# A change to a kernel

A Trainium2 kernel in raw Bass. Each change is traced through the code before it is run; then its result is given, and at the end why.

## The inputs

From the reference program:

~~~python
kernel_name = 'mk_conv_seq_d2_conv_nchw512_25f242'
~~~

The reference program's inputs, by name, type and shape:

~~~text
x: float32 [8, 512, 32, 32]
L0_conv_gamma: float32 [512]
L0_conv_beta: float32 [512]
L0_conv_w_qkv: float32 [1536, 512]
L0_conv_b_qkv: float32 [1536]
L0_conv_w_proj: float32 [512, 512]
L0_conv_b_proj: float32 [512]
L1_conv_gn_gamma: float32 [512]
L1_conv_gn_beta: float32 [512]
L1_conv_q_w: float32 [512, 512]
L1_conv_q_b: float32 [512]
L1_conv_k_w: float32 [512, 512]
L1_conv_k_b: float32 [512]
L1_conv_v_w: float32 [512, 512]
L1_conv_v_b: float32 [512]
L1_conv_proj_w: float32 [512, 512]
L1_conv_proj_b: float32 [512]
~~~

## The kernel

This version passes the check below. Parts that the changes do not touch are left out, as marked.

~~~python
from contextlib import ExitStack
import concourse.bass as bass
from concourse import mybir
ALU = mybir.AluOpType
ACT = mybir.ActivationFunctionType
AX = mybir.AxisListType
F32 = mybir.dt.float32
F32R = mybir.dt.float32r
P = 128
B, C, N = 8, 512, 1024
HEADS, GROUPS = 8, 32
HD = C // HEADS
KT = C // P
MT = N // P
HALF = 512
NH = N // HALF
PAIRS = HEADS // 2
BLK = 2 * MT
GRP = HALF // P
SCALE0 = float(HD) ** -0.5
SCALE1 = float(C) ** -0.5
# ... lines 22 to 25 left out
S_POST = S_PRE + (PAIRS - 1) * S_PAIR + BLK + KT
S_BATCH = S_POST + KT + MT // 2 + MT
T_PAIR = 2 * BLK
T_POST = PAIRS * T_PAIR
T_BATCH = T_POST + 2 + 2 * MT
O_GN1 = 4 * PAIRS
# ... lines 32 to 34 left out
M_BATCH = PAIRS * BLK + MT
R_BATCH = 4 * PAIRS + NH
G_BATCH = 4 * PAIRS
E_PRE, E_PAIR = 5, 6
E_K1 = E_PRE + (PAIRS - 1) * E_PAIR + 1
E_V1 = E_K1 + KT
# ... lines 41 to 48 stand in the diff
        def sem(name):
            return ctx.enter_context(nc.semaphore(name))
        def dram(name, shape):
            return nc.dram_tensor(name, shape, F32, kind="Internal").ap()
        WQK_D = dram("wqk_split", [PAIRS + 1, P, 2 * KT * 2 * P])
        WV_D = dram("wv_split", [P, 2 * KT * C])
        WP_D = dram("wp_split", [PAIRS, P, 2 * C])
        M1_D = dram("m1_split", [P, 2 * KT * C])
# ... lines 57 to 63 stand in the diff
        pb_hi = at("pb_hi", [P, MT, HALF], 0, F32R)
# ... lines 65 to 72 stand in the diff
        vp = sb("vp", [P, MT, 4 * HD], F32R)
        wqk = sb("wqk", [P, 2, KT, 2 * P], F32R)
        wp = sb("wp", [P, 2, C], F32R)
        trow = sb("trow", [P, N])
        tw = sb("tw", [P, 2, KT, P], F32R)
        otmp = sb("otmp", [P, HALF])
        osum = sb("osum", [P, HALF])
# ... lines 80 to 86 stand in the diff
        bst = sb("bst", [P, KT, NH, 6])
        mv = sb("mv", [P, KT, 2])
        gs = sb("gs", [P, 8, KT])
        expo = sb("expo", [P, KT])
        nmax = sb("nmax", [P, 4])
        rmax = sb("rmax", [P, 4])
        pspare = sb("pspare", [P, 4])
        spare = sb("spare", [P, 8])
        rsum = sb("rsum", [P, 2, GRP])
        rinv = sb("rinv", [P, 2, GRP])
        rb = sb("rb", [P, 2, HALF])
        sps = [ctx.enter_context(nc.psum_tensor(f"sps{i}", [P, N], F32)) for i in range(2)]
        tps = [ctx.enter_context(nc.psum_tensor(f"tps{i}", [P, HALF], F32)) for i in range(2)]
        ops = [ctx.enter_context(nc.psum_tensor(f"ops{i}", [P, HALF], F32)) for i in range(2)]
        BQ0, BK0, BV0, BP0, G0, BE0, BQ1, BK1, BV1, BP1, G1, BE1 = range(12)
        KB1, TWC, BO0, BO1 = range(4)
        ptv = pt[:].rearrange("p (l m n) -> p l m n", l=2, m=MT)
        wbig = [pt[:, i * 2 * KT * C:(i + 1) * 2 * KT * C].rearrange("p (l k n) -> p l k n", l=2, k=KT)
                for i in range(2)]
        pts = [[ptv[:, 0], ptv[:, 1]], [pb_hi[:], pb_lo[:]]]
        vpx = vp[:].rearrange("p m (x d) -> p m x d", x=4)
        v32x = v32[:].rearrange("p m (q e d) -> p m q e d", q=PAIRS, e=2)
        wqkf = wqk[:].rearrange("p l k n -> p (l k n)").bitcast(F32)
        wpf = wp[:].rearrange("p l n -> p (l n)").bitcast(F32)
        wvf = pt[:, 0:2 * KT * C].bitcast(F32)
# ... lines 112 to 115 left out
        s_free = [sem("s_free0"), sem("s_free1")]
        t_ready = [sem("t_ready0"), sem("t_ready1")]
        t_done = sem("t_done")
        hi_done = sem("hi_done")
        o_ready = [sem("o_ready0"), sem("o_ready1")]
        o_done = sem("o_done")
# ... lines 122 to 127 left out
        rb_free = sem("rb_free")
        o3_hi = sem("o3_hi")
        o_hi = sem("o_hi")
        o_split = sem("o_split")
# ... lines 132 to 139 left out
        gn_coef = sem("gn_coef")
        gn_val = sem("gn_val")
        gn_hi = sem("gn_hi")
        gn_lo = sem("gn_lo")
        x_in = sem("x_in")
        y_set = sem("y_set")
        wqk_in = sem("wqk_in")
        wp_in = sem("wp_in")
        wv_in = sem("wv_in")
# ... lines 149 to 158 stand in the diff
        def s_unit(b, u):
            return u % 2, b * (S_BATCH // 2) + u // 2
        def s_pair(b, p, j):
            return j % 2, b * (S_BATCH // 2) + p * (S_PAIR // 2) + (S_PRE + j) // 2
        def o_unit(b, u):
            return u % 2, b * (O_BATCH // 2) + 1 + u // 2
# ... lines 165 to 219 stand in the diff
                sp.dma_start(R_D[slot].rearrange("g p -> p g"), rinv[:, slot, :],
                             allow_slow_non_contiguous=True).then_inc(r_mid, 16)
                sp.wait_ge(r_mid, 16 * (c + 1))
                src = R_D[slot].rearrange("g p -> (g p)").rearrange("(a n) -> a n", a=1)
                sp.dma_start(rb[:, slot, :], src.broadcast_to([P, HALF])).then_inc(r_in, 16)
            def after_qk(k_unit, q_unit, weights):
                sp.wait_ge(s_free[k_unit[0]], k_unit[1] + 2)
                for t in range(2, 6):
                    a, z = own[t % 2], other[t % 2]
                    sp.dma_start(kq[z, t, :].bitcast(F32), kq[a, t, :].bitcast(F32)).then_inc(k_dup, 16)
                sp.wait_ge(s_ready[q_unit[0]], q_unit[1] + 1)
                sp.dma_start(wqkf, weights).then_inc(wqk_in, 16)
# ... lines 232 to 237 stand in the diff
                    after_qk(s_pair(b, p, BLK), s_pair(b, p, BLK + 1), WQK_D[p + 2])
                    proj = s_pair(b, p, BLK + 1 + KT)
                    sp.wait_ge(s_ready[proj[0]], proj[1] + 1)
                    sp.dma_start(wpf, WP_D[p + 1]).then_inc(wp_in, 16)
                for g in range(4):
                    spread_inverse(b * R_BATCH + 4 * (PAIRS - 1) + g, g % 2)
                pv = o_unit(b, O_GN1 - 2)
                sp.wait_ge(o_ready[pv[0]], pv[1] + 1)
                sp.dma_start(pt[:, 0:2 * KT * C].bitcast(F32), M1_D).then_inc(m_in, 16)
                sp.dma_start(pt[:, 2 * KT * C:].bitcast(F32), M2_D).then_inc(m_in, 16)
# ... lines 248 to 250 left out
                sp.dma_start(xin[:], x[bass.ds(following, 1)].rearrange("b p k n -> (b p) k n")).then_inc(x_in, 16)
                proj = s_unit(b, S_POST - 1)
                sp.wait_ge(s_ready[proj[0]], proj[1] + 1)
                sp.dma_start(wpf, WP_D[0]).then_inc(wp_in, 16)
                for h in range(NH):
                    spread_inverse(b * R_BATCH + 4 * PAIRS + h, h)
                    for c in range(KT):
                        if h == NH - 1 and c == KT - 1:
                            bank, n = o_unit(b, O_BATCH - 1)
                            sp.wait_ge(o_ready[bank], n + 1)
                            sp.dma_start(wvf, WV_D).then_inc(wv_in, 16)
                        sp.wait_ge(o_done, o_count(b, O_PV1 + h * KT + c))
                        cols = slice(h * HALF, (h + 1) * HALF)
                        sp.dma_start(out[b, :, c, cols], y[:, c, cols]).then_inc(y_out, 16)
# ... lines 265 to 307 stand in the diff
            def split_mm(dst, left, right):
                n = len(left)
                for k in range(n):
                    for i, (a, w) in enumerate(((0, 0), (0, 1), (1, 0))):
                        ins = mm(dst, left[k][a], right[k][w], start=k == 0 and i == 0,
                                 stop=k == n - 1 and i == 2)
                return ins
            def cut(t, lo, hi):
                return [[t[:, l, k, lo:hi] for l in range(2)] for k in range(KT)]
            def gn_matmul(b, which, u, i):
                bank, n = o_unit(b, u + i)
                pe.wait_ge(o_done, o_count(b, u + i) - 2)
                pe.wait_ge(gn_stat, b * (2 * (KT + 1)) + which * (KT + 1) + KT + i)
                src = mv[:, :, 0] if i == 0 else gs[:, 1, :]
                mm(ops[bank][:, 0:KT], gm[:], src, start=True, stop=True).then_inc(o_ready[bank], 1)
            def two_halves(unit, left, right, arrival=None):
                dst = s_take(unit)
                for k in range(KT):
                    if arrival is not None:
                        pe.wait_ge(gn_lo, arrival + k + 1)
                    for h in range(2):
                        for i, (a, w) in enumerate(((0, 0), (0, 1), (1, 0))):
                            last = mm(dst[:, h * HALF:(h + 1) * HALF], left(h, k, a), right(h, k, w),
                                      start=k == 0 and i == 0, stop=k == KT - 1 and i == 2)
                last.then_inc(s_ready[unit[0]], 1)
# ... lines 333 to 339 left out
            def scores0(unit, i):
                head, m = i // MT, i % MT
                dst = s_take(unit)
                for h in range(NH):
                    for l in range(2):
                        last = mm(dst[:, h * HALF:(h + 1) * HALF], kq[:, head, m * P:(m + 1) * P],
                                  kq[:, 2 + 2 * l + head, h * HALF:(h + 1) * HALF], start=l == 0, stop=l == 1)
                last.then_inc(s_ready[unit[0]], 1)
            def transposes(t, unit, i):
                pe.wait_ge(s_free[unit[0]], unit[1] + 2)
                for h in range(2):
                    pe.wait_ge(t_done, t + h + 1)
                    for j in range(4):
                        last = nc.tensor.transpose(tps[h][:, j * P:(j + 1) * P],
                                                   pr[:, i % 2, (4 * h + j) * P:(4 * h + j + 1) * P], idn[:])
                    last.then_inc(t_ready[h], 1)
            def pv0(b, p, g, tiles):
                if tiles[0] == 0:
                    if g % 2 == 0:
                        pe.wait_ge(vp_done, b * HEADS + p * 2 + (g // 2 + 1))
                    pe.wait_ge(o_done, b * O_BATCH + p * 4 + (2 + g + 1))
                    pe.wait_ge(t_done, b * T_BATCH + p * T_PAIR + (2 * GRP * (g + 1) + 2))
                head = g // 2
                for m in tiles:
                    for l in range(2):
                        last = mm(ops[g % 2][:], vp[:, m, head * P:(head + 1) * P], pts[g % 2][l][:, m, :],
                                  start=m == 0 and l == 0, stop=m == MT - 1 and l == 1)
                if tiles[-1] == MT - 1:
                    last.then_inc(o_ready[g % 2], 1)
            def projection(b, p, h, units):
                pe.wait_ge(o_split, b * G_BATCH + p * 4 + (h + 3 + 1))
                for j, unit in enumerate(units):
                    dst = s_take(unit)
                    for c in range(2):
                        t = 2 * j + c
                        last = split_mm(dst[:, c * HALF:(c + 1) * HALF],
                                        [[wp[:, l, t * P:(t + 1) * P] for l in range(2)]],
                                        [[kq[:, 6 + l, h * HALF:(h + 1) * HALF] for l in range(2)]])
                    last.then_inc(s_ready[unit[0]], 1)
            def pair(b, p, unit_of, more):
                pe.wait_ge(k_dup, b * (64 * PAIRS) + p * 64 + 64)
                scores0(unit_of(0), 0)
                scores0(unit_of(1), 1)
                for i in range(BLK):
                    if i + 2 < BLK:
                        scores0(unit_of(i + 2), i + 2)
                    transposes(b * T_BATCH + p * T_PAIR + 2 * i, unit_of(i), i)
                    if i >= GRP:
                        shares = (0, 3, 6, 8, 8) if i >= BLK - GRP else (0, 2, 4, 6, 8)
                        if shares[i % GRP] < shares[i % GRP + 1]:
# ... lines 390 to 396 stand in the diff
                pv0(b, p, 3, range(MT))
# ... lines 398 to 407 stand in the diff
                v_units(b, 2, wbig[0])
                with pe.Fori(0, PAIRS - 1) as p:
                    pair(b, p, lambda j: s_pair(b, p, j), True)
                pair(b, PAIRS - 1, lambda j: s_unit(b, S_PRE + (PAIRS - 1) * S_PAIR + j), False)
# ... lines 412 to 414 left out
                for c in range(KT):
                    channel_unit(s_unit(b, S_POST + c), wbig[0], c * P, b * (2 * KT) + KT if c == 0 else None)
                for h in range(NH):
                    pe.wait_ge(t_done, b * T_BATCH + (T_POST + h + 1))
                    split_mm(tps[h][:], cut(tw, 0, P), cut(xn, h * HALF, (h + 1) * HALF)).then_inc(t_ready[h], 1)
                v_units(b, S_POST + KT, wbig[1])
                def scores1(i):
                    unit = s_unit(b, S_POST + KT + MT // 2 + i)
                    dst = s_take(unit)
                    for h in range(NH):
                        last = split_mm(dst[:, h * HALF:(h + 1) * HALF], cut(xn, i * P, (i + 1) * P),
                                        [[kq[:, l * KT + k, h * HALF:(h + 1) * HALF] for l in range(2)]
                                         for k in range(KT)])
                    last.then_inc(s_ready[unit[0]], 1)
                def pv1(h):
                    pe.wait_ge(t_done, b * T_BATCH + (T_POST + 2 + 2 * GRP * (h + 1) + 2))
                    for c in range(KT):
                        bank, n = o_unit(b, O_PV1 + h * KT + c)
                        pe.wait_ge(o_done, o_count(b, O_PV1 + h * KT + c) - 2)
# ... lines 434 to 449 left out
        def _(act):
            def hi_of(dst, src, bias, sem, scale=1.0):
                nc.scalar.activation(dst, src, ACT.Identity, bias=bias, scale=scale).then_inc(sem, 1)
            def group_norm(b, src, which):
                act.wait_ge(gn_coef, b * 2 + (which + 1))
                for k in range(KT):
                    hi_of(xn[:, 0, k, :], src[:, k, :], gs[:, 3, k:k + 1], gn_hi, gs[:, 6, k:k + 1])
# ... lines 457 to 459 left out
            def exp(i, m, unit, free):
# ... lines 461 to 463 left out
                nc.scalar.activation(pr[:, i % 2, :], sps[unit[0]][:], ACT.Exp, bias=nmax[:, i % 4:i % 4 + 1],
                                     accum_out=rsum[:, i // GRP % 2, i % GRP:i % GRP + 1]).then_inc(s_free[unit[0]], 1)
            def p_hi(t, i, buf):
                for h in range(2):
                    act.wait_ge(t_ready[h], t + 1)
                    dst = pts[buf][0][:, 4 * h:4 * h + 4, i % GRP * P:(i % GRP + 1) * P]
                    nc.scalar.activation(dst, tps[h][:].rearrange("p (m n) -> p m n", m=4),
                                         ACT.Identity, bias=0.0).then_inc(hi_done, 1)
            def move(b, p, g):
                e = g // 2
                act.wait_ge(o_ready[g % 2], b * (O_BATCH // 2) + p * 2 + (1 + g // 2 + 1))
                act.wait_ge(o_done, b * O_BATCH + p * 4 + (2 + g + 2))
                nc.scalar.activation(otmp[own[e], :], ops[g % 2][other[e], :], ACT.Identity,
                                     bias=0.0).then_inc(o_moved, 1)
            def v_hi(p, e):
                src = v32x[:, :, p, e] if isinstance(p, int) else v32[:, :, bass.ds(p * 2 * HD + e * HD, HD)]
                nc.scalar.activation(vpx[:, :, 3 * e, :], src, ACT.Identity, bias=0.0).then_inc(ev_hi, 1)
            def qk_hi(unit, slot, col, p):
                src = filled(unit)
                for e in range(2):
                    bias = vec[own[e], col, p:p + 1] if isinstance(p, int) else vec[own[e], col, bass.ds(p, 1)]
                    hi_of(kq[own[e], slot + e, :], src[own[e], :], bias, ev_hi)
            def pair(b, p, unit_of, more):
# ... lines 487 to 490 left out
                for i in range(BLK):
# ... lines 492 to 498 left out
                    p_hi(tn + i, i, g % 2)
# ... lines 500 to 506 left out
                    qk_hi(unit_of(BLK), 2, BK0, p + 1)
                    qk_hi(unit_of(BLK + 1), 0, BQ0, p + 1)
                    v_hi(p + 1, 0)
                move(b, p, 3)
# ... lines 511 to 518 stand in the diff
                for u in range(MT // 2):
                    unit = s_unit(b, 2 + u)
                    src = filled(unit)
                    nc.scalar.activation(v32[:, 2 * u:2 * u + 2, :], src[:].rearrange("p (m c) -> p m c", m=2),
                                         ACT.Identity, bias=0.0).then_inc(s_free[unit[0]], 1)
                    if u == 0:
# ... lines 525 to 530 stand in the diff
                v_hi(0, 0)
                with act.Fori(0, PAIRS - 1) as p:
                    pair(b, p, lambda j: s_pair(b, p, j), True)
                pair(b, PAIRS - 1, lambda j: s_unit(b, S_PRE + (PAIRS - 1) * S_PAIR + j), False)
                group_norm(b, y, 1)
                for c in range(KT):
                    hi_of(kq[:, c, :], filled(s_unit(b, S_POST + c))[:], der[:, KB1, c:c + 1], ev_hi)
                for u in range(MT // 2):
                    src = filled(s_unit(b, S_POST + KT + u))
                    nc.scalar.activation(v[:, 2 * u:2 * u + 2, 0:C], src[:].rearrange("p (m c) -> p m c", m=2),
                                         ACT.Identity, bias=0.0).then_inc(ev_hi, 1)
                first = S_POST + KT + MT // 2
                tn = b * (T_BATCH // 2) + (T_POST // 2 + 1)
                m = b * M_BATCH + PAIRS * BLK
                exp(0, m, s_unit(b, first), None)
                exp(1, m + 1, s_unit(b, first + 1), None)
                for i in range(MT):
# ... lines 548 to 550 left out
                    p_hi(tn + i, i, 0)
                    if i + 2 < MT:
                        exp(i + 2, m + i + 2, s_unit(b, first + i + 2), tn + i + 1)
                group_norm(b, xin, 2)
        @block.vector
        def _(dve):
# ... lines 557 to 605 stand in the diff
            def gn_stats(src, k, h):
                op.bn_stats(bst[:, k, h, :], src[:, k, h * HALF:(h + 1) * HALF]).then_inc(gn_step, 1)
            def gn_mean(b, which):
                dve.wait_ge(gn_step, b * (2 * GN_STEPS) + (which * GN_STEPS + NH * KT))
                op.memset(spare[:, 6:7], 0.0)
                for k in range(KT):
                    op.bn_aggr(mv[:, k, :], bst[:, k, :, :].rearrange("p h s -> p (h s)")).then_inc(gn_stat, 1)
            def gn_deviation(b, which, u):
# ... lines 614 to 617 left out
                op.tensor_tensor(gs[:, 0, :], mv[:, :, 0], ops[bank][:, 0:KT], ALU.subtract).then_inc(gn_step, 1)
                op.tensor_copy(gs[:, 2, :], ops[bank][:, 0:KT]).then_inc(o_done, 1)
                dve.wait_ge(gn_step, step0 + 1)
                op.tensor_tensor(gs[:, 4, :], gs[:, 0, :], gs[:, 0, :], ALU.mult).then_inc(gn_step, 1)
                dve.wait_ge(gn_step, step0 + 2)
                op.tensor_tensor(gs[:, 1, :], gs[:, 4, :], mv[:, :, 1], ALU.add).then_inc(gn_stat, 1)
            def gn_variance(b, u, eps):
                bank, n = o_unit(b, u + 1)
                dve.wait_ge(o_ready[bank], n + 1)
                op.tensor_scalar(gs[:, 5, :], ops[bank][:, 0:KT], eps, None, ALU.add).then_inc(o_done, 1)
            def gn_coefficients(b, which, u, gamma, beta):
                step0 = b * (2 * GN_STEPS) + (which * GN_STEPS + NH * KT)
                dve.wait_ge(gn_pow, b * 2 + (which + 1))
                op.tensor_tensor(gs[:, 6, :], gs[:, 7, :], vec[:, gamma, :], ALU.mult).then_inc(gn_step, 1)
                dve.wait_ge(o_done, o_count(b, u))
                dve.wait_ge(gn_step, step0 + 3)
                op.tensor_tensor(gs[:, 4, :], gs[:, 2, :], gs[:, 6, :], ALU.mult).then_inc(gn_step, 1)
                dve.wait_ge(gn_step, step0 + 4)
                op.tensor_tensor(gs[:, 3, :], vec[:, beta, :], gs[:, 4, :], ALU.subtract).then_inc(gn_coef, 1)
                dve.wait_ge(gn_coef, b * 2 + (which + 1))
            def gn_apply(b, which, src, k):
                done = b * (2 * KT) + (which * KT + k)
                if k >= 2:
                    dve.wait_ge(gn_lo, done - 1)
                op.tensor_scalar(pr[:, k % 2, :], src[:, k, :], gs[:, 6, k:k + 1], gs[:, 3, k:k + 1],
                                 ALU.mult, ALU.add).then_inc(gn_val, 1)
                dve.wait_ge(gn_val, done + 1)
                dve.wait_ge(gn_hi, done + 1)
                op.tensor_tensor(xn[:, 1, k, :], pr[:, k % 2, :], xn[:, 0, k, :].bitcast(F32),
                                 ALU.subtract).then_inc(gn_lo, 1)
            def lo_of(dst, src, bias, hi, sem):
                op.scalar_tensor_tensor(out=dst, in0=src, scalar=bias, in1=hi.bitcast(F32), op0=ALU.add,
                                        op1=ALU.subtract).then_inc(sem, 1)
# ... lines 651 to 673 left out
            def p_lo_part(m, i, buf):
                for h in range(2):
                    dve.wait_ge(hi_done, m * 2 + h + 1)
                    cols = slice(i % GRP * P, (i % GRP + 1) * P)
                    hi, lo = (t[:, 4 * h:4 * h + 4, cols] for t in pts[buf])
                    op.tensor_tensor(lo, tps[h][:].rearrange("p (m n) -> p m n", m=4), hi.bitcast(F32),
                                     ALU.subtract).then_inc(t_done, 1)
            def inverse(unit, i, sent=None):
                if sent is not None:
                    dve.wait_ge(r_mid, sent)
                dve.wait_ge(s_free[unit[0]], unit[1] + 2)
                slot = i // GRP % 2
                op.reciprocal(rinv[:, slot, :], rsum[:, slot, :]).then_inc(inv_done, 1)
            def joined(b, p, g):
# ... lines 688 to 690 left out
                dve.wait_ge(o_split, c + 1)
                op.tensor_tensor(osum[own[e], :], ops[g % 2][own[e], :], otmp[own[e], :], ALU.add).then_inc(o_done, 1)
            def add_projection(h, j, unit, last):
                cols = slice(h * HALF, (h + 1) * HALF)
                src = filled(unit)
                two = y[:, 2 * j:2 * j + 2, cols]
                op.tensor_tensor(two, src[:].rearrange("p (c n) -> p c n", c=2), two, ALU.add).then_inc(s_free[unit[0]], 1)
                if last:
                    dve.wait_ge(s_free[unit[0]], unit[1] + 2)
                    for c in range(2):
                        gn_stats(y, 2 * j + c, h)
            def pair(b, p, unit_of, more):
# ... lines 703 to 718 left out
                at = BLK
                if more:
# ... lines 721 to 724 left out
                    at += 2
                dve.wait_ge(y_set, b * KT + KT)
                joined(b, p, 3)
                w, cols = own[1], slice(HALF, 2 * HALF)
                dve.wait_ge(o_done, b * O_BATCH + p * 4 + (2 + 3 + 3))
                dve.wait_ge(r_in, b * (16 * R_BATCH) + p * 64 + 64)
                op.tensor_tensor(osum[w, :], osum[w, :], rb[w, 1, :], ALU.mult).then_inc(rb_free, 1)
                add_projection(0, 0, unit_of(at), not more)
                dve.wait_ge(rb_free, b * R_BATCH + p * 4 + (3 + 3))
                dve.wait_ge(o3_hi, b * PAIRS + p + 1)
                op.tensor_tensor(kq[w, 7, cols], osum[w, :], kq[w, 6, cols].bitcast(F32), ALU.subtract).then_inc(o_split, 1)
                add_projection(0, 1, unit_of(at + 1), not more)
                add_projection(1, 0, unit_of(at + 2), not more)
                add_projection(1, 1, unit_of(at + 3), not more)
            dve.wait_ge(x_in, 16)
            for k in range(KT):
# ... lines 741 to 751 stand in the diff
                v_lo(b * E_BATCH + 4, 0, 0)
                with dve.Fori(0, PAIRS - 1) as p:
                    pair(b, p, lambda j: s_pair(b, p, j), True)
                pair(b, PAIRS - 1, lambda j: s_unit(b, S_PRE + (PAIRS - 1) * S_PAIR + j), False)
                gn_mean(b, 1)
# ... lines 757 to 761 left out
                for c in range(KT):
# ... lines 763 to 765 left out
                    lo_of(kq[:, KT + c, :], src[:], der[:, KB1, c:c + 1], kq[:, c, :], s_free[unit[0]])
                for h in range(NH):
                    dve.wait_ge(t_ready[h], b * (T_BATCH // 2) + (T_POST // 2 + 1))
                    op.tensor_scalar(trow[:, h * HALF:(h + 1) * HALF], tps[h][:], t0[:], None, ALU.add).then_inc(t_done, 1)
                for u in range(MT // 2):
# ... lines 771 to 773 left out
                    op.tensor_tensor(v[:, 2 * u:2 * u + 2, C:], src[:].rearrange("p (m c) -> p m c", m=2),
                                     v[:, 2 * u:2 * u + 2, 0:C].bitcast(F32), ALU.subtract).then_inc(s_free[unit[0]], 1)
                dve.wait_ge(t_done, b * T_BATCH + (T_POST + 2 + 2))
                m = b * M_BATCH + PAIRS * BLK
                def row_max1(i):
# ... lines 779 to 785 left out
                    op.tensor_scalar(nmax[:, i % 4:i % 4 + 1], rmax[:, i % 4:i % 4 + 1], -1.0, None,
                                     ALU.mult).then_inc(maxed, 1)
                def residual(h, c):
                    if c == 0:
                        dve.wait_ge(r_in, b * (16 * R_BATCH) + 16 * (4 * PAIRS + h + 1))
                    u = O_PV1 + h * KT + c
                    bank, n = o_unit(b, u)
                    cols = slice(h * HALF, (h + 1) * HALF)
                    dve.wait_ge(o_ready[bank], n + 1)
                    op.tensor_tensor(osum[:], ops[bank][:], rb[:, h, :], ALU.mult).then_inc(o_scaled, 1)
                    dve.wait_ge(o_scaled, b * (NH * KT) + (h * KT + c + 1))
                    op.scalar_tensor_tensor(out=y[:, c, cols], in0=osum[:], scalar=der[:, BO1, c:c + 1],
                                            in1=y[:, c, cols], op0=ALU.add, op1=ALU.add).then_inc(o_done, 1)
                    dve.wait_ge(o_done, o_count(b, u))
                    if c == KT - 1:
                        op.memset(spare[:, 0:1], 0.0).then_inc(rb_free, 1)
# ... lines 802 to 834 left out
        def _(pool):
            op = nc.gpsimd
            def group_norm(b, u):
                pool.wait_ge(o_done, o_count(b, u + 1))
                op.tensor_tensor(gs[:, 7, :], gs[:, 5, :], expo[:], ALU.pow).then_inc(gn_pow, 1)
            def pair(b, p):
                for g in range(3):
                    c = b * (3 * PAIRS) + p * 3 + g
                    w = own[g // 2]
                    cols = slice(g % 2 * HALF, (g % 2 + 1) * HALF)
                    pool.wait_ge(o_done, b * O_BATCH + p * 4 + (2 + g + 3))
                    pool.wait_ge(r_in, b * (16 * R_BATCH) + p * 64 + 16 * (g + 1))
                    op.tensor_tensor(kq[w, 6, cols], osum[w, :], rb[w, g % 2, :], ALU.mult).then_inc(o_hi, 1)
                    pool.wait_ge(o_hi, c + 1)
                    op.tensor_tensor(osum[w, :], osum[w, :], rb[w, g % 2, :], ALU.mult).then_inc(rb_free, 1)
                    pool.wait_ge(rb_free, b * R_BATCH + p * 4 + (g + 3))
                    op.tensor_tensor(kq[w, 7, cols], osum[w, :], kq[w, 6, cols].bitcast(F32),
                                     ALU.subtract).then_inc(o_split, 1)
            pool.wait_ge(p_one, 2)
            for n, (s, by) in enumerate(((o_split, 1), (rb_free, 1), (rb_free, 1), (y_out, 16))):
                op.memset(pspare[:, n:n + 1], 0.0).then_inc(s, by)
            group_norm(0, -2)
            with pool.Fori(0, B) as b:
                with pool.Fori(0, PAIRS) as p:
                    pair(b, p)
                group_norm(b, O_GN1)
                group_norm(b, O_GN0)
    return nc
def kernel(**inputs):
    import numpy as _np
# ... lines 865 to 867 left out
    def arr(name):
        return _np.asarray(inputs[name])
    def column(a):
        return _np.ascontiguousarray(a.reshape(-1, P).T)
# ... lines 872 to 884 stand in the diff
    for name, a in given.items():
        a = _np.ascontiguousarray(a)
        arrays[f"in_{name}"] = a
        args[name] = nc.dram_tensor(f"in_{name}", a.shape, _mybir.dt.from_np(a.dtype), kind="ExternalInput").ap()
    args["out"] = nc.dram_tensor("out_x", (B, P, KT, N), _mybir.dt.float32, kind="ExternalOutput").ap()
    attention_blocks(nc, **args)
    r = _run(nc, [arrays], core_ids=[0])
    got = r.results[0]["out_x"]
    return _np.ascontiguousarray(got.transpose(0, 2, 1, 3)).reshape(B, C, 32, 32)
~~~

## The check

Each version is built for the chip and then run in the instruction-level simulator with its race detector on. The run must end, and the outputs must be finite and agree with the reference within bounds. A version can fail by a data race, a semaphore race, a deadlock, NaN or inf, wrong values, a read of memory that it has not written, or a refusal by the build. The simulator fills memory that was never written with NaN and refuses most reads of bytes that still belong to an earlier tile. The race detector takes semaphore waits and drains, with what follows from them, as order. Queue order serves between TensorE's matmuls and transposes, except in the row-tile case below; on another engine it does not order a compute instruction's write after an earlier compute instruction's read, whatever the distance. It also counts as data races, when nothing orders them, two engines on one PSUM bank and 32-partition quadrant, reads included; two matmuls from different row tiles of one tiling mode into one bank and quadrant; and two Pool instructions in which different Q7 cores both read or both write the same 16 partitions, the cores being counted from each operand's start partition. A wait on an engine's compute instruction covers its earlier compute instructions. Most reads of SBUF or PSUM bytes last written under another tensor's name are refused, padding included.

## Change 1, to the kernel above

~~~diff
--- before.py
+++ after.py
@@ -41,8 +41,7 @@
 E_BATCH = E_V1 + MT // 2
 GN_STEPS = NH * KT + 4
 assert S_BATCH % 2 == 0 and S_PAIR % 2 == 0 and S_POST % 2 == 0 and T_BATCH % 2 == 0 and O_BATCH % 2 == 0
-def attention_blocks(nc, x, wq0, wk0, wv0, wp0, bq0, bk0, bv0, bp0, g0, be0,
-                     wq1, wk1, wv1, wp1, bq1, bk1, bv1, bp1, g1, be1, ident, gmean, out):
+def attention_blocks(nc, x, wq0, wk0, wv0, wp0, wq1, wk1, wv1, wp1, vectors, ident, gmean, out):
     with ExitStack() as ctx:
         def sb(name, shape, dt=F32):
             return ctx.enter_context(nc.sbuf_tensor(name, shape, dt))
@@ -57,7 +56,7 @@
         M2_D = dram("m2_split", [P, 2 * KT * C])
         R_D = dram("inverse_sums", [2, GRP, P])
         base = (nc.sbuf_base + 31) // 32 * 32
-        sb("arena", [P, 3 * KT * N])
+        sb("arena", [P, 5 * KT * N])
         def at(name, shape, k, dt=F32):
             return nc.alloc_sbuf_tensor_at(name, shape, dt, offset=base + 4 * k)
         xin = at("xin", [P, KT, N], 0)
@@ -65,8 +64,9 @@
         v = at("v", [P, MT, 2 * C], KT * N, F32R)
         v32 = at("v32", [P, MT, C], KT * N)
         pb_lo = at("pb_lo", [P, MT, HALF], 2 * KT * N, F32R)
+        xn = at("xn", [P, 2, KT, N], 3 * KT * N, F32R)
+        w_raw = at("w_raw", [P, 4, KT, C], 3 * KT * N)
         y = sb("y", [P, KT, N])
-        xn = sb("xn", [P, 2, KT, N], F32R)
         kq = sb("kq", [P, 8, N], F32R)
         pt = sb("pt", [P, 2 * MT * HALF], F32R)
         pr = sb("pr", [P, 2, N])
@@ -80,7 +80,7 @@
         idn = sb("idn", [P, P])
         gm = sb("gm", [P, P])
         ones = sb("ones", [P, P])
-        vec = sb("vec", [P, 14, KT])
+        vec = sb("vec", [P, 12, KT])
         der = sb("der", [P, 4, KT])
         bb = sb("bb", [P, KT])
         t0 = sb("t0", [P, 1])
@@ -149,10 +149,12 @@
         m_in = sem("m_in")
         y_out = sem("y_out")
         c_in = sem("c_in")
-        p_in = [sem("p_in0"), sem("p_in1")]
-        p_hi = sem("p_hi")
-        p_lo = sem("p_lo")
-        p_out = [sem("p_out0"), sem("p_out1")]
+        WQ0, WK0, WV0, WP0, M1, M2 = range(6)
+        w_in = [sem(f"{n}_in") for n in ("wq0", "wk0", "wv0", "wp0", "wk1_wq1", "wv1_wp1")]
+        w_hi = [sem(f"{n}_hi") for n in ("wq0", "wk0", "wv0", "wp0", "m1", "m2")]
+        w_lo = [sem(f"{n}_lo") for n in ("wq0", "wk0", "wv0", "wp0", "m1", "m2")]
+        qk_out = sem("qk_out")
+        w_out = sem("w_out")
         p_mm = sem("p_mm")
         p_vec = sem("p_vec")
         p_one = sem("p_one")
@@ -165,55 +167,61 @@
         def o_count(b, u):
             return b * O_BATCH + 2 + u + 1 + 2
         block = ctx.enter_context(nc.Block())
-        WQ0, M1, WK0, M2, WV0, WP0 = range(6)
-        stages = [(wq0,), (wk1, wq1), (wk0,), (wv1, wp1), (wv0,), (wp0,)]
-        loaded = [16 * sum(len(w) for w in stages[n % 2:n + 1:2]) for n in range(len(stages))]
-        stores = [2 * k for k in (PAIRS + 1, 1, PAIRS + 1, 1, 1, PAIRS)]
-        stored = [16 * sum(stores[n % 2:n + 1:2]) for n in range(len(stages))]
-        part = [slice(n % 2 * C, (n % 2 + 1) * C) for n in range(len(stages))]
-        wa = v32[:].rearrange("p m c -> p (m c)").rearrange("p (k n) -> p k n", k=KT)
-        wb = y[:]
+        def halves(t):
+            return [t[:, :, h * C:(h + 1) * C] for h in range(2)]
+        def split_place(t):
+            return t.rearrange("p (l k n) -> p l k n", l=2, k=KT)
+        wk1_raw, wq1_raw = halves(y[:])
+        wv1_raw, wp1_raw = halves(v32[:].rearrange("p m c -> p (m c)").rearrange("p (k n) -> p k n", k=KT))
+        raw = {n: w_raw[:, n] for n in (WQ0, WK0, WV0, WP0)}
+        split = {WQ0: split_place(kq[:, 0:4, :].rearrange("p a n -> p (a n)")),
+                 WK0: split_place(kq[:, 4:8, :].rearrange("p a n -> p (a n)")),
+                 WV0: wbig[0], M1: wbig[1],
+                 WP0: split_place(pb_lo[:].rearrange("p m n -> p (m n)")),
+                 M2: split_place(y[:].bitcast(F32R).rearrange("p k n -> p (k n)"))}
+        scales = {WQ0: SCALE0, M1: SCALE1}
+        QK_OUT, W_OUT = 2 * 16 * (PAIRS + 1), 16 * (PAIRS + 2)
         @block.sync
         def _(sp):
-            for i, a in enumerate((bq0, bk0, bv0, bp0, g0, be0, bq1, bk1, bv1, bp1, g1, be1)):
-                sp.dma_start(vec[:, i, :], a).then_inc(c_in, 16)
-            sp.dma_start(idn[:], ident).then_inc(c_in, 16)
-            sp.dma_start(gm[:], gmean).then_inc(c_in, 16)
+            def load(dst, w, n):
+                sp.dma_start(dst, w.rearrange("(k p) n -> p k n", p=P)).then_inc(w_in[n], 16)
+            load(wk1_raw, wk1, M1)
+            load(wq1_raw, wq1, M1)
+            for dst, a in ((vec, vectors), (idn, ident), (gm, gmean)):
+                sp.dma_start(dst[:], a).then_inc(c_in, 16)
             sp.dma_start(xin[:], x[0]).then_inc(x_in, 16)
-            def load(n):
-                if n >= 2:
-                    sp.wait_ge(p_lo, KT * (n - 1))
-                if n == WP0:
-                    sp.wait_ge(p_mm, 2 + 2 * KT)
-                for dst, w in zip((wa, wb), stages[n]):
-                    sp.dma_start(dst[:, :, part[n]], w.rearrange("(k p) n -> p k n", p=P)).then_inc(p_in[n % 2], 16)
-            load(0)
-            load(1)
-            for n in range(len(stages)):
-                sp.wait_ge(p_lo, KT * (n + 1))
-                for l in range(2):
-                    src = xn[:, l, :, part[n]].bitcast(F32)
-                    done = p_out[n % 2]
-                    if n in (WQ0, WK0):
-                        at_k = int(n == WK0) * P
-                        for p in range(PAIRS + 1):
-                            dst = WQK_D[p].rearrange("p (l k n) -> p l k n", l=2, k=KT)
-                            q = p % PAIRS
-                            sp.dma_start(dst[:, l, :, at_k:at_k + P], src[:, :, q * P:(q + 1) * P]).then_inc(done, 16)
-                    elif n == WP0:
-                        for p in range(PAIRS):
-                            sp.dma_start(WP_D[p].rearrange("p (l n) -> p l n", l=2)[:, l, :],
-                                         src[:, p, :]).then_inc(done, 16)
-                    else:
-                        dst = {WV0: WV_D, M1: M1_D, M2: M2_D}[n]
-                        sp.dma_start(dst.rearrange("p (l k n) -> p l k n", l=2, k=KT)[:, l], src).then_inc(done, 16)
-                if n + 2 < len(stages):
-                    load(n + 2)
+            load(raw[WQ0], wq0, WQ0)
+            load(raw[WK0], wk0, WK0)
+            load(raw[WP0], wp0, WP0)
+            load(wv1_raw, wv1, M2)
+            load(wp1_raw, wp1, M2)
+            load(raw[WV0], wv0, WV0)
+            for n in (WQ0, WK0):
+                sp.wait_ge(w_lo[n], KT)
+                src = split[n].bitcast(F32).rearrange("p l k n -> p (l k) n")
+                cols = slice((n == WK0) * P, (n == WK0) * P + P)
+                sp.dma_start(wqk[:].bitcast(F32).rearrange("p l k n -> p (l k) n")[:, :, cols],
+                             src[:, :, 0:P]).then_inc(wqk_in, 16)
+                for p in range(PAIRS + 1):
+                    dst = WQK_D[p].rearrange("p (a n) -> p a n", a=2 * KT)
+                    q = p % PAIRS
+                    sp.dma_start(dst[:, :, cols], src[:, :, q * P:(q + 1) * P]).then_inc(qk_out, 16)
+            def store_whole(n, dst, sem):
+                sp.dma_start(dst, split[n].bitcast(F32).rearrange("p l k n -> p (l k n)")).then_inc(sem, 16)
+            sp.wait_ge(w_lo[M1], KT)
+            store_whole(M1, M1_D, w_out)
+            sp.wait_ge(w_lo[WP0], KT)
+            src = split[WP0].bitcast(F32)
+            sp.dma_start(wp[:].bitcast(F32), src[:, :, 0, :]).then_inc(wp_in, 16)
+            for p in range(PAIRS):
+                sp.dma_start(WP_D[p].rearrange("p (l n) -> p l n", l=2), src[:, :, p, :]).then_inc(w_out, 16)
+            sp.wait_ge(wv_in, 16)
+            store_whole(WV0, WV_D, w_out)
+            sp.wait_ge(w_lo[M2], KT - 2)
             for i in range(2):
-                sp.wait_ge(p_out[i], stored[-2 + i])
-            sp.dma_start(wvf, WV_D).then_inc(wv_in, 16)
-            sp.dma_start(wqkf, WQK_D[0]).then_inc(wqk_in, 16)
-            sp.dma_start(wpf, WP_D[0]).then_inc(wp_in, 16)
+                sp.wait_ge(s_free[i], 1)
+            store_whole(M2, M2_D, y_out)
+            sp.wait_ge(qk_out, QK_OUT)
             def spread_inverse(c, slot):
                 sp.wait_ge(rb_free, c + 1)
                 sp.wait_ge(inv_done, c + 1)
@@ -232,6 +240,8 @@
             with sp.Fori(0, B) as b:
                 following = sp.snap((b + 1) % B)
                 after_qk(s_unit(b, 0), s_unit(b, 1), WQK_D[1])
+                sp.wait_ge(w_out, W_OUT)
+                sp.wait_ge(y_out, 16)
                 with sp.Fori(0, PAIRS - 1) as p:
                     for g in range(4):
                         spread_inverse(b * R_BATCH + p * 4 + g, g % 2)
@@ -265,43 +275,23 @@
             sp.wait_ge(y_out, 16 + 16 * B * KT * NH)
             sp.wait_ge(wv_in, 16 * (B + 1))
             sp.wait_ge(x_in, 16 * (B + 1))
-            sp.wait_ge(wqk_in, 16 * (B * PAIRS + 1))
+            sp.wait_ge(wqk_in, 16 * (B * PAIRS + 2))
             sp.wait_ge(wp_in, 16 * (B * PAIRS + 1))
         @block.tensor
         def _(pe):
             mm = nc.tensor.matmul
-            def by_vector(dst, w, col, n):
+            def by_vector(dst, w, col):
                 for c in range(KT):
                     for k in range(KT):
-                        ins = mm(dst[:, c:c + 1], w[:, k, part[n]][:, c * P:(c + 1) * P], vec[:, col, k:k + 1],
+                        ins = mm(dst[:, c:c + 1], w[:, k, c * P:(c + 1) * P], vec[:, col, k:k + 1],
                                  start=k == 0, stop=k == KT - 1)
                 return ins
-            def product(n):
+            def product(left, right):
                 for c in range(KT):
                     for k in range(KT):
                         ins = mm(sps[c // 2][:, c % 2 * HALF:(c % 2 + 1) * HALF],
-                                 wa[:, k, part[n]][:, c * P:(c + 1) * P], wb[:, k, part[n]],
-                                 start=k == 0, stop=k == KT - 1)
+                                 left[:, k, c * P:(c + 1) * P], right[:, k, :], start=k == 0, stop=k == KT - 1)
                     ins.then_inc(p_mm, 1)
-            pe.wait_ge(c_in, 16 * 14)
-            pe.wait_ge(p_in[1], loaded[M1])
-            pe.wait_ge(p_vec, 1)
-            pe.wait_ge(p_one, 1)
-            by_vector(ops[1][:, 0:KT], wb, BK1, M1)
-            by_vector(ops[1][:, KT:2 * KT], wa, BQ1, M1)
-            for k in range(KT):
-                last = mm(ops[1][:, 2 * KT:2 * KT + 1], ones[:], bb[:, k:k + 1], start=k == 0, stop=k == KT - 1)
-            last.then_inc(p_mm, 1)
-            product(M1)
-            pe.wait_ge(p_in[1], loaded[M2])
-            by_vector(ops[0], wb, BV1, M2).then_inc(p_mm, 1)
-            pe.wait_ge(p_lo, KT * (M1 + 1))
-            product(M2)
-            pe.wait_ge(p_in[1], loaded[WP0])
-            pe.wait_ge(p_vec, 7 + 2 * KT - 1)
-            by_vector(ops[0], wa, BV0, WP0).then_inc(p_mm, 1)
-            pe.wait_ge(p_lo, KT * len(stages))
-            pe.wait_ge(p_vec, 7 + 2 * KT)
             def s_take(unit):
                 pe.wait_ge(s_free[unit[0]], unit[1] + 1)
                 return sps[unit[0]]
@@ -390,7 +380,7 @@
                             pv0(b, p, i // GRP - 1, range(shares[i % GRP], shares[i % GRP + 1]))
                 at = BLK
                 if more:
-                    pe.wait_ge(wqk_in, b * (16 * PAIRS) + p * 16 + 32)
+                    pe.wait_ge(wqk_in, b * (16 * PAIRS) + p * 16 + 48)
                     channel_unit(unit_of(BLK), wqk, P)
                     channel_unit(unit_of(BLK + 1), wqk, 0)
                     at += 2
@@ -398,10 +388,28 @@
                 pe.wait_ge(wp_in, b * (16 * PAIRS) + p * 16 + 16)
                 projection(b, p, 0, (unit_of(at), unit_of(at + 1)))
                 projection(b, p, 1, (unit_of(at + 2), unit_of(at + 3)))
+            pe.wait_ge(w_in[M1], 32)
+            product(wk1_raw, wq1_raw)
+            pe.wait_ge(c_in, 16 * 3)
             gn_matmul(0, 0, -2, 0)
+            pe.wait_ge(p_vec, 1)
+            pe.wait_ge(p_one, 1)
+            by_vector(tps[0][:, 0:KT], wq1_raw, BK1)
+            by_vector(tps[0][:, KT:2 * KT], wk1_raw, BQ1)
+            for k in range(KT):
+                last = mm(tps[0][:, 2 * KT:2 * KT + 1], ones[:], bb[:, k:k + 1], start=k == 0, stop=k == KT - 1)
+            last.then_inc(p_mm, 1)
             gn_matmul(0, 0, -2, 1)
+            pe.wait_ge(w_in[WP0], 16)
+            by_vector(tps[1][:, 0:KT], raw[WP0], BV0).then_inc(p_mm, 1)
+            pe.wait_ge(w_in[M2], 32)
+            pe.wait_ge(w_lo[M1], KT)
+            product(wv1_raw, wp1_raw)
+            pe.wait_ge(p_vec, 6 + 2 * KT)
+            by_vector(tps[0][:, 0:KT], wp1_raw, BV1).then_inc(p_mm, 1)
             with pe.Fori(0, B) as b:
-                pe.wait_ge(wqk_in, b * (16 * PAIRS) + 16)
+                pe.wait_ge(p_vec, 7 + 2 * KT)
+                pe.wait_ge(wqk_in, b * (16 * PAIRS) + 32)
                 channel_unit(s_unit(b, 0), wqk, P, b * (2 * KT))
                 channel_unit(s_unit(b, 1), wqk, 0)
                 pe.wait_ge(wv_in, b * 16 + 16)
@@ -511,8 +519,23 @@
                 act.wait_ge(rb_free, b * R_BATCH + p * 4 + (3 + 3))
                 cols = slice(HALF, 2 * HALF)
                 nc.scalar.activation(kq[own[1], 6, cols], osum[own[1], :], ACT.Identity, bias=0.0).then_inc(o3_hi, 1)
+            def merged_hi(n, done, k):
+                act.wait_ge(p_mm, done + k + 1)
+                nc.scalar.activation(split[n][:, 0, k, :], sps[k // 2][:, k % 2 * HALF:(k % 2 + 1) * HALF],
+                                     ACT.Identity, bias=0.0, scale=scales.get(n, 1.0)).then_inc(w_hi[n], 1)
+            for k in range(KT):
+                if k == 0:
+                    act.wait_ge(c_in, 16 * 3)
+                merged_hi(M1, 0, k)
             act.wait_ge(x_in, 16)
-            group_norm(0, xin, 0)
+            act.wait_ge(gn_coef, 1)
+            for k in range(KT):
+                hi_of(xn[:, 0, k, :], xin[:, k, :], gs[:, 3, k:k + 1], gn_hi, gs[:, 6, k:k + 1])
+                if k % 2 == 1:
+                    merged_hi(M2, KT + 2, k - 1)
+                    merged_hi(M2, KT + 2, k)
+            act.wait_ge(qk_out, QK_OUT)
+            act.wait_ge(wqk_in, 32)
             with act.Fori(0, B) as b:
                 qk_hi(s_unit(b, 0), 2, BK0, 0)
                 qk_hi(s_unit(b, 1), 0, BQ0, 0)
@@ -525,6 +548,8 @@
                         act.wait_ge(y_out, b * (16 * KT * NH) + 16)
                     nc.scalar.activation(y[:, u, :], xin[:, u, :], ACT.Identity,
                                          bias=der[:, BO0, u:u + 1]).then_inc(y_set, 1)
+                act.wait_ge(w_out, W_OUT)
+                act.wait_ge(wp_in, 16)
                 for u in range(S_PRE - 2, S_PRE):
                     unit = s_unit(b, u)
                     act.wait_ge(s_free[unit[0]], unit[1] + 2)
@@ -557,49 +582,43 @@
             op = nc.vector
             op.memset(ones[:], 1.0).then_inc(p_one, 1)
             op.memset(expo[:], -0.5).then_inc(p_one, 1)
-            for n, s in enumerate((s_free[0], s_free[1], t_done, t_done, o_done, o_done)):
+            for n, s in enumerate((t_done, t_done, o_done, o_done)):
                 op.memset(spare[:, n:n + 1], 0.0).then_inc(s, 1)
-            dve.wait_ge(c_in, 16 * 14)
+            dve.wait_ge(c_in, 16 * 3)
             dve.wait_ge(p_one, 2)
             op.tensor_tensor(bb[:], vec[:, BQ1, :], vec[:, BK1, :], ALU.mult).then_inc(p_vec, 1)
             op.tensor_scalar(vec[:, BQ0, :], vec[:, BQ0, :], SCALE0, None, ALU.mult).then_inc(p_vec, 1)
-            for n in range(len(stages)):
-                dve.wait_ge(p_in[n % 2], loaded[n])
-                if n >= 2:
-                    dve.wait_ge(p_out[n % 2], stored[n - 2])
-                scale = {WQ0: SCALE0, M1: SCALE1}.get(n, 1.0)
-                if n == M1:
-                    dve.wait_ge(p_mm, 1)
-                    op.tensor_scalar(der[:, KB1, :], ops[1][:, 0:KT], SCALE1, None, ALU.mult).then_inc(p_vec, 1)
-                    op.tensor_scalar(der[:, TWC, :], ops[1][:, KT:2 * KT], SCALE1, None, ALU.mult).then_inc(p_vec, 1)
-                    op.tensor_scalar(t0[:], ops[1][:, 2 * KT:2 * KT + 1], SCALE1, None, ALU.mult).then_inc(p_vec, 1)
-                    dve.wait_ge(p_vec, 5)
-                    for k in range(KT):
-                        op.tensor_scalar(tw[:, 0, k, :], ones[:], der[:, TWC, k:k + 1], None, ALU.mult).then_inc(p_vec, 1)
-                    dve.wait_ge(p_vec, 5 + KT)
-                    for k in range(KT):
-                        op.scalar_tensor_tensor(out=tw[:, 1, k, :], in0=ones[:], scalar=der[:, TWC, k:k + 1],
-                                                in1=tw[:, 0, k, :].bitcast(F32), op0=ALU.mult,
-                                                op1=ALU.subtract).then_inc(p_vec, 1)
-                if n == M2:
-                    dve.wait_ge(p_mm, 2 + KT)
-                    op.tensor_tensor(der[:, BO1, :], ops[0][:, 0:KT], vec[:, BP1, :], ALU.add).then_inc(p_vec, 1)
+            def lo_part(n, k, src, sem, by=1):
+                dve.wait_ge(w_hi[n], k + 1)
+                op.scalar_tensor_tensor(out=split[n][:, 1, k, :], in0=src, scalar=scales.get(n, 1.0),
+                                        in1=split[n][:, 0, k, :].bitcast(F32), op0=ALU.mult,
+                                        op1=ALU.subtract).then_inc(sem, by)
+            def split_weight(n):
+                dve.wait_ge(w_in[n], 16)
                 for k in range(KT):
-                    if n not in (M1, M2):
-                        src = wa[:, k, part[n]]
+                    op.tensor_scalar(split[n][:, 0, k, :], raw[n][:, k, :], scales.get(n, 1.0), None,
+                                     ALU.mult).then_inc(w_hi[n], 1)
+                    if n == WV0:
+                        lo_part(n, k, raw[n][:, k, :], wv_in, 16 // KT)
                     else:
-                        dve.wait_ge(p_mm, (1 if n == M1 else 2 + KT) + k + 1)
-                        src = sps[k // 2][:, k % 2 * HALF:(k % 2 + 1) * HALF]
-                    op.tensor_scalar(xn[:, 0, k, part[n]], src, scale, None, ALU.mult).then_inc(p_hi, 1)
-                    dve.wait_ge(p_hi, KT * n + k + 1)
-                    op.scalar_tensor_tensor(out=xn[:, 1, k, part[n]], in0=src, scalar=scale,
-                                            in1=xn[:, 0, k, part[n]].bitcast(F32), op0=ALU.mult,
-                                            op1=ALU.subtract).then_inc(p_lo, 1)
-            dve.wait_ge(p_mm, 3 + 2 * KT)
-            op.tensor_tensor(der[:, BO0, :], ops[0][:, 0:KT], vec[:, BP0, :], ALU.add).then_inc(p_vec, 1)
-            dve.wait_ge(p_vec, 7 + 2 * KT)
-            for i in range(2):
-                dve.wait_ge(p_out[i], stored[-2 + i])
+                        lo_part(n, k, raw[n][:, k, :], w_lo[n])
+            def split_merged(n, ks):
+                for k in ks:
+                    lo_part(n, k, sps[k // 2][:, k % 2 * HALF:(k % 2 + 1) * HALF],
+                            s_free[k // 2] if n == M2 and k % 2 == 1 else w_lo[n])
+            def bias_terms():
+                dve.wait_ge(p_mm, KT + 1)
+                op.tensor_scalar(der[:, KB1, :], tps[0][:, 0:KT], SCALE1, None, ALU.mult).then_inc(p_vec, 1)
+                op.tensor_scalar(der[:, TWC, :], tps[0][:, KT:2 * KT], SCALE1, None, ALU.mult).then_inc(p_vec, 1)
+                op.tensor_scalar(t0[:], tps[0][:, 2 * KT:2 * KT + 1], SCALE1, None, ALU.mult).then_inc(p_vec, 1)
+                dve.wait_ge(p_vec, 5)
+                for k in range(KT):
+                    op.tensor_scalar(tw[:, 0, k, :], ones[:], der[:, TWC, k:k + 1], None, ALU.mult).then_inc(p_vec, 1)
+                dve.wait_ge(p_vec, 5 + KT)
+                for k in range(KT):
+                    op.scalar_tensor_tensor(out=tw[:, 1, k, :], in0=ones[:], scalar=der[:, TWC, k:k + 1],
+                                            in1=tw[:, 0, k, :].bitcast(F32), op0=ALU.mult,
+                                            op1=ALU.subtract).then_inc(p_vec, 1)
             def filled(unit):
                 dve.wait_ge(s_ready[unit[0]], unit[1] + 1)
                 return sps[unit[0]]
@@ -741,11 +760,27 @@
                 for h in range(NH):
                     gn_stats(xin, k, h)
             gn_mean(0, 0)
+            split_weight(WQ0)
+            split_weight(WK0)
+            split_merged(M1, range(KT))
             gn_deviation(0, 0, -2)
+            split_weight(WP0)
+            split_weight(WV0)
+            bias_terms()
             gn_variance(0, -2, EPS0)
+            dve.wait_ge(p_mm, KT + 2)
+            op.tensor_tensor(der[:, BO0, :], tps[1][:, 0:KT], vec[:, BP0, :], ALU.add).then_inc(p_vec, 1)
+            dve.wait_ge(p_vec, 6 + 2 * KT)
+            for n in (WQ0, WK0, WP0):
+                dve.wait_ge(w_lo[n], KT)
+            dve.wait_ge(wv_in, 16)
             gn_coefficients(0, 0, -2, G0, BE0)
             for k in range(KT):
                 gn_apply(0, 0, xin, k)
+                if k % 2 == 1:
+                    split_merged(M2, (k - 1, k))
+            dve.wait_ge(p_mm, 2 * KT + 3)
+            op.tensor_tensor(der[:, BO1, :], tps[0][:, 0:KT], vec[:, BP1, :], ALU.add).then_inc(p_vec, 1)
             with dve.Fori(0, B) as b:
                 k_lo(s_unit(b, 0), b * E_BATCH, 0)
                 q_lo(s_unit(b, 1), b * E_BATCH + 2, 0)
@@ -872,13 +907,13 @@
     wqkv, bqkv = arr("L0_conv_w_qkv"), arr("L0_conv_b_qkv")
     xl = arr("x").reshape(B, KT, P, N).transpose(0, 2, 1, 3)
     gmean = _np.kron(_np.eye(P * GROUPS // C), _np.full((C // GROUPS,) * 2, GROUPS / C)).astype(_np.float32)
+    vectors = [bqkv[0:C], bqkv[C:2 * C], bqkv[2 * C:]] + [arr(n) for n in (
+        "L0_conv_b_proj", "L0_conv_gamma", "L0_conv_beta", "L1_conv_q_b", "L1_conv_k_b", "L1_conv_v_b",
+        "L1_conv_proj_b", "L1_conv_gn_gamma", "L1_conv_gn_beta")]
     given = dict(
         x=xl, wq0=wqkv[0:C].T, wk0=wqkv[C:2 * C].T, wv0=wqkv[2 * C:].T, wp0=arr("L0_conv_w_proj").T,
-        bq0=column(bqkv[0:C]), bk0=column(bqkv[C:2 * C]), bv0=column(bqkv[2 * C:]),
-        bp0=column(arr("L0_conv_b_proj")), g0=column(arr("L0_conv_gamma")), be0=column(arr("L0_conv_beta")),
         wq1=arr("L1_conv_q_w"), wk1=arr("L1_conv_k_w"), wv1=arr("L1_conv_v_w"), wp1=arr("L1_conv_proj_w").T,
-        bq1=column(arr("L1_conv_q_b")), bk1=column(arr("L1_conv_k_b")), bv1=column(arr("L1_conv_v_b")),
-        bp1=column(arr("L1_conv_proj_b")), g1=column(arr("L1_conv_gn_gamma")), be1=column(arr("L1_conv_gn_beta")),
+        vectors=_np.stack([column(a) for a in vectors], axis=1),
         ident=_np.eye(P, dtype=_np.float32), gmean=gmean)
     nc = _bacc.Bacc("TRN2", target_bir_lowering=False, num_devices=1)
     arrays, args = {}, {}
~~~

### Trace

1. Diff in order.
 - Signature: twelve vector inputs become one `vectors`.
 - Arena: 3 to 5 `KT * N`. `xn` moves to offset `3 * KT * N` and shares bytes with the new `w_raw`. `vec` goes from 14 to 12 columns.
 - Semaphores: `p_in`, `p_hi`, `p_lo` and `p_out` go. `w_in`, `w_hi`, `w_lo`, `qk_out` and `w_out` come.
 - Places: raw halves lie in `y` and `v32`; splits lie in `kq`, `pt`, `pb_lo` and `y`.
 - SP: new loads and stores, with M2's store counted on `y_out`; then new waits at the loop head. The final `wqk_in` total rises by 16.
 - PE: prologue rewritten, using `sps`, `tps`, `ops`. The `wqk_in` thresholds rise by 16.
 - ACT: `merged_hi` added, plus waits on `qk_out`, `wqk_in`, `w_out`, `wp_in`.
 - DVE: the `s_free` memsets go; split helpers come and M2 feeds `s_free`.
 - Host: stacks `vectors`.
 - Pool has no hunk.

2. Space. The arena gains 2*4*1024*4 = 32 KiB and the separate `xn` of 2*4*1024*4 = 32 KiB goes. `vec` shrinks. `w_raw` is 4*4*512 = 8192 words, exactly `xn`'s size. The total does not grow.

3. Do `xn` writes wait for every `w_raw` reader? The readers are DVE's `split_weight` and PE's `by_vector(tps[1][:, 0:KT], raw[WP0], BV0)`. Before `gn_coefficients`, DVE waits `p_mm` 6, `w_lo` 4 for WQ0, WK0, WP0, and `wv_in` 16. ACT's first `xn` write waits `gn_coef` 1. All four raw weights are therefore finished with, and `xn` is rewritten under its own name before PE reads it.

4. `p_mm` counts. M1's product gives 1 to 4, the bias terms 5, BV0 6, M2's product 7 to 10, BV1 11. The waits are `k + 1`, 5, 6, `KT + 2 + k + 1` = 7 to 10, and 11. They match. `p_vec`: 2 early, 3 to reach 5, 4 to reach 9, 4 to reach 13, BO0 14 = `6 + 2 * KT`, BO1 15 = `7 + 2 * KT`. They match too.

5. PSUM reuse. M2's product overwrites `sps` after `pe.wait_ge(w_lo[M1], KT)`; each `w_lo` step follows the ACT read through `w_hi`. BV1 overwrites `tps[0]` after `p_vec` 14, past the three readers. Each product chunk is 512 fp32, one bank. Batch use of `sps` needs `s_free` 1, and this now comes from M2's k = 1 for bank pair 0 and k = 3 for bank pair 1. `w_lo[M2]` thus ends at 2, which `KT - 2` expects.

6. Could the prologue deadlock? ACT does M1's highs first. DVE does stats, WQ0, WK0, then M1's lows, then waits for PE's first group-norm matmul, which needs only `w_in[M1]`, `gn_stat`, `o_done` and `c_in`. `bias_terms` needs `p_mm` 5, which needs `p_vec` 1 and `p_one` 1. `gn_coefficients` needs Pool's `gn_pow`, fed by `gn_variance`. In the apply loop, M2 pairs alternate with ACT in the same order (k = 1, then k = 3). SP's loads wait for nothing. No cycle appears.

7. `wv_in`: four DVE steps of `16 // KT` = 4 make 16; later DMAs add 16 per batch, and the end value `16 * (B + 1)` agrees. `wqk_in`: two in-place copies make 32, and b = 0, p = 0 waits 48 for the load in `after_qk`. `w_out` receives M1, four WP and WV0 = 6 DMAs, equal to `PAIRS + 2`.

8. Reuse of split places. `kq` is first rewritten by ACT's `qk_hi`, after `qk_out` and `wqk_in` 32, so both DMA readers have ended. `pb_lo` and `pt` are rewritten in the pairs, after ACT's waits on `w_out` and `wp_in`. Raw `v32` is read by PE before BV1's increment; PE waits `p_vec` 15 before batch units, so ACT's `v32` write follows.

9. The remaining place is `y`, which holds M2's split. Its reader is `store_whole(M2, M2_D, y_out)`. Its next writer is ACT in batch 0: `nc.scalar.activation(y[:, u, :], xin[:, u, :], ...)`, guarded by `act.wait_ge(y_out, b * (16 * KT * NH) + 16)`, which is 16 at b = 0. Who else increments `y_out`? Pool, in a part the diff does not touch: `for n, (s, by) in enumerate(((o_split, 1), (rb_free, 1), (rb_free, 1), (y_out, 16)))`. Hunk offsets confirm this: 741 maps to 760 and adds 16 lines, and 872 maps to 907, the same 35, so nothing between was removed. Pool's memset brings `y_out` to 16 just after `p_one` 2, and M2's store brings it to 32.

10. Is that ambiguous or determined? M2's store needs `s_free` 1, which follows `gn_coefficients`, which follows Pool's `gn_pow`, issued after that memset. Pool's increment therefore always comes first, and the wait at 16 is always met by Pool alone. It says nothing about the DMA. This is less a contest of increments than a wait that no longer guards.

11. Does anything else hold ACT's `y` write behind the store? Ahead of it ACT waits on `qk_out`, `wqk_in` and filled units 0 to 2. Those units need `s_free`, whose increments do not wait for the store. The `w_out` wait comes after the `y` writes and does not count M2. SP's own order does not help either: the Trainium skill's DMA page gives the completion semaphore as the ordering, and the DMAs that ACT waits for ahead of this write were issued before the store, so they prove nothing about this read. The ACT write to `y` and the DMA's read of `y` are unordered, and a late read would store activations into `M2_D`.

12. Further effects. SP's `sp.wait_ge(y_out, 16)` is equally empty, so the later load from `M2_D` is not covered by it. For b = 1 ACT waits 144, while the full total after batch 0 is 32 + 128 = 160. The wait can pass with an output store outstanding. That comes a whole batch later.

13. Weighing. Counts, banks, aliases and the wait graph hold elsewhere. The surplus 16 on `y_out` leaves ACT's batch 0 write of `y` unordered with the M2 store's read on every schedule. It is met before the batch 1 semaphore ambiguity and before any value could be compared. The forecast is a data race on `y`, with a semaphore race on `y_out` the nearest alternative.

Verdict before the run: it fails with a data race (chance of passing: 4 in 100).

### Result

The version failed with a data race.

~~~text
RaceCondition: Single-core race (core 0)
WRITE(y) without proper synchronization with prior op READ(y) that updates y_out to 32, but this WRITE only waited on y_out >= 16. The prior op is SDMA packets on HWDGE queue of SP (qSPDynamicHW) engines 0,1,2,3,4,5,6,7,8,9,10,11,12,13,14,15 (#31 on engine 0).
Prior Instruction I-98 :  SP DMACopy wait:S[s_free1]>=1 out=[dt.float32@m2_split_set:[[4096, 128], [1, 4096]]] in=[dt.float32@y_set:[[4096, 128], [1, 4096]]] queue=qSPDynamicHW mode=Copy oob_is_err=True cce_op=AluOpType.bypass single_packet=False ant_dge_precooked=True  update:S[y_out]+=16
Current Instruction I-2579 : ACT Activation wait:S[y_out]>=R[Activation_tmp_2576] out=[dt.float32@y_set:[[4096, 128], [1, 1024]]] in=[dt.float32@xin_49_set:[[4096, 128], [1, 1024]], dt.float32@der_set+8:[[16, 128], [1, 1]], 1, 0] func=ActivationFunctionType.Identity  update:S[y_set]++1
~~~

## Trying a fix

Steps 9 to 11 found this fault. The prior READ(y) is I-98, SP's `m2_split` store that takes `y_out` to 32; the WRITE(y) is I-2579, ACT's batch 0 activation from `xin`, waiting only for 16. Pool's memset supplies that 16. Dropping its surplus increment restores both waits and the later totals.

~~~diff
--- before.py
+++ after.py
@@ -887,5 +887,5 @@
                                      ALU.subtract).then_inc(o_split, 1)
             pool.wait_ge(p_one, 2)
-            for n, (s, by) in enumerate(((o_split, 1), (rb_free, 1), (rb_free, 1), (y_out, 16))):
+            for n, (s, by) in enumerate(((o_split, 1), (rb_free, 1), (rb_free, 1))):
                 op.memset(pspare[:, n:n + 1], 0.0).then_inc(s, by)
             group_norm(0, -2)
~~~

Only the M2 store can now bring `y_out` to 16, so ACT's write of `y` and SP's later load from `M2_D` follow it. Batch 1's 144 is 16 + 128, and SP's final total is exact. The store needs `w_lo[M2]` and `s_free`, neither of which waits on `y_out`, so no cycle appears. The remaining risk is a second race in the rewritten prologue that the early stop hid, perhaps over left-out lines. Chance of passing: 85 in 100.

The patched version passed the check.

The run confirms that, without Pool's seed, every wait on `y_out` and the whole prologue pass the check; the patched version was not run on a chip. This is a cure that adds no surplus order: ACT's first write of `y` now waits for the M2 store, as its printed guard intends. No part of the change is given up; `pspare` merely keeps a column that the memsets no longer use.

## Why change 1 failed

The deciding rule is that a wait for a count guards a DMA only if the count cannot be reached without that DMA's full increment. It follows from the race message and from the Trainium skill's DMA page, where only the full completion increment shows that a DMA has finished.

Before change 1 the same seed and wait were harmless. The prologue only loaded `y` as raw weights, their readers finished before batch 0, and no prologue DMA read it.

On a chip. The overwrite is equally unordered, and `M2_D` could receive activations. No chip was run.

The trace in hindsight. The forecast was right. Step 9 decided it: it found Pool's untouched `(y_out, 16)` and put M2's store at 32. Steps 10 and 11 hold as well: Pool's increment comes first, and no other wait covers the DMA's read.

Recounted: `w_out` takes 1 + 4 + 1 = 6 DMAs, `p_vec` reaches 15, and the offset 741 to 760 plus 16 lines gives 35, as does 872 to 907.

The result settles the race on `y`. Step 12's second fault, 144 waited against 160 after batch 0, was not reached by the failing run. The patched version lacks it, since 16 + 128 = 144 there, and its SP wait for 16 is met only by the store.

To carry over. When a change makes a real DMA supply the increment that a placeholder used to give a semaphore, check that the placeholder is removed and recount the first wait, because a leftover seed can satisfy it before the DMA finishes.
